# Expert tile prefetch: slot rows loaded four tiles ahead, with each tile's gate weight and scatter index copied into small side buffers

A Trainium2 kernel in raw Bass, reviewed for correctness before it was run.

## The reference

~~~python
import numpy as np
import jax
import jax.numpy as jnp
def _softmax(x, axis=-1):
    return jax.nn.softmax(x, axis=axis)
def _gelu(x):
    return jax.nn.gelu(x, approximate=True)
def _silu(x):
    return jax.nn.silu(x)
def _sigmoid(x):
    return jax.nn.sigmoid(x)
def _layernorm(x, axis=-1, eps=1e-05):
    m = jnp.mean(x, axis=axis, keepdims=True)
    v = jnp.var(x, axis=axis, keepdims=True)
    return (x - m) / jnp.sqrt(v + eps)
def _scatter_add(tgt, idx, src, axis=0):
    return tgt.at[idx].add(src)
def _segment_sum(src, seg, n):
    return jax.ops.segment_sum(src, seg, n)
kernel_name = 'mk_prb_d2_jaxref_r8_03e24e'
def setup_inputs(seed: int=0):
    np.random.seed(seed)
    _w = jnp.asarray
    def _L0_attn_setup():
        import jax, jax.numpy as jnp
        import numpy as np
        EMBED = 128
        HEADS = 16
        HEAD_DIM = EMBED // HEADS
        key = jax.random.key(seed)
        ks = jax.random.split(key, 9)
        s = 1.0 / np.sqrt(EMBED)
        x = jax.random.normal(ks[0], (2, 256, EMBED), dtype=jnp.float32)
        Wq = jax.random.uniform(ks[1], (EMBED, EMBED), jnp.float32, -s, s)
        bq = jax.random.uniform(ks[2], (EMBED,), jnp.float32, -s, s)
        Wk = jax.random.uniform(ks[3], (EMBED, EMBED), jnp.float32, -s, s)
        bk = jax.random.uniform(ks[4], (EMBED,), jnp.float32, -s, s)
        Wv = jax.random.uniform(ks[5], (EMBED, EMBED), jnp.float32, -s, s)
        bv = jax.random.uniform(ks[6], (EMBED,), jnp.float32, -s, s)
        Wo = jax.random.uniform(ks[7], (EMBED, EMBED), jnp.float32, -s, s)
        bo = jax.random.uniform(ks[8], (EMBED,), jnp.float32, -s, s)
        return {'x': x, 'Wq': Wq, 'bq': bq, 'Wk': Wk, 'bk': bk, 'Wv': Wv, 'bv': bv, 'Wo': Wo, 'bo': bo}
    _L0_attn_in = _L0_attn_setup()
    def _L0_ffn_setup():
        import jax, jax.numpy as jnp
        import numpy as np
        HIDDEN_SIZE = 128
        NUM_EXPERTS = 8
        MOE_INTERMEDIATE_SIZE = 176
        NUM_EXPERTS_PER_TOK = 2
        SHARED_EXPERT_INTERMEDIATE_SIZE = 352
        B, T = (2, 128)
        W_SCALE = 0.02
        key = jax.random.key(seed)
        ks = jax.random.split(key, 8)
        H, E, I, SI = (HIDDEN_SIZE, NUM_EXPERTS, MOE_INTERMEDIATE_SIZE, SHARED_EXPERT_INTERMEDIATE_SIZE)
        return {'x': jax.random.normal(ks[0], (B, T, H), jnp.float32), 'gate_w': jax.random.normal(ks[1], (E, H), jnp.float32) * W_SCALE, 'experts_gate_up': jax.random.normal(ks[2], (E, 2 * I, H), jnp.float32) * W_SCALE, 'experts_down': jax.random.normal(ks[3], (E, H, I), jnp.float32) * W_SCALE, 'shared_gate_w': jax.random.normal(ks[4], (SI, H), jnp.float32) * W_SCALE, 'shared_up_w': jax.random.normal(ks[5], (SI, H), jnp.float32) * W_SCALE, 'shared_down_w': jax.random.normal(ks[6], (H, SI), jnp.float32) * W_SCALE, 'shared_expert_gate_w': jax.random.normal(ks[7], (1, H), jnp.float32) * W_SCALE}
    _L0_ffn_in = _L0_ffn_setup()
    def _L1_attn_setup():
        import jax, jax.numpy as jnp
        import numpy as np
        import math
        NUM_HEADS = 8
        EMB = 128
        HEAD_DIM = 128
        B, T = (1, 512)
        def sinusoidal_pe(T, d, dtype=jnp.float32):
            pos = jnp.arange(T, dtype=dtype)[:, None]
            inv_freq = jnp.exp(-math.log(10000.0) * jnp.arange(0, d, 2, dtype=dtype) / d)
            ang = pos * inv_freq[None, :]
            pe = jnp.zeros((T, d), dtype=dtype)
            pe = pe.at[:, 0::2].set(jnp.sin(ang))
            pe = pe.at[:, 1::2].set(jnp.cos(ang))
            return pe
        key = jax.random.key(seed)
        ks = jax.random.split(key, 6)
        s = lambda fan_in: 1.0 / math.sqrt(fan_in)
        x = jax.random.normal(ks[0], (B, T, EMB), dtype=jnp.float32)
        Wq = jax.random.normal(ks[1], (EMB, NUM_HEADS * HEAD_DIM), dtype=jnp.float32) * s(EMB)
        bq = jax.random.normal(ks[2], (NUM_HEADS * HEAD_DIM,), dtype=jnp.float32) * s(EMB)
        Wkv = jax.random.normal(ks[3], (EMB, 2 * HEAD_DIM), dtype=jnp.float32) * s(EMB)
        bkv = jax.random.normal(ks[4], (2 * HEAD_DIM,), dtype=jnp.float32) * s(EMB)
        Wo = jax.random.normal(ks[5], (NUM_HEADS * HEAD_DIM, EMB), dtype=jnp.float32) * s(NUM_HEADS * HEAD_DIM)
        return {'x': x, 'Wq': Wq, 'bq': bq, 'Wkv': Wkv, 'bkv': bkv, 'Wo': Wo}
    _L1_attn_in = _L1_attn_setup()
    def _L1_ffn_setup():
        import jax, jax.numpy as jnp
        import numpy as np
        NUM_EXPERTS = 8
        IN_FEATURES = 128
        HIDDEN_FEATURES = 512
        GATE_DIM = 16
        EPS = 0.0001
        key = jax.random.key(seed)
        ks = jax.random.split(key, 7)
        hidden_states = jax.random.normal(ks[0], (1, 256, IN_FEATURES), dtype=jnp.float32)
        wg_red = jax.random.normal(ks[1], (GATE_DIM, IN_FEATURES), dtype=jnp.float32) * 0.02
        wg = jax.random.normal(ks[2], (NUM_EXPERTS, GATE_DIM), dtype=jnp.float32)
        w1 = jax.random.uniform(ks[3], (NUM_EXPERTS, IN_FEATURES, HIDDEN_FEATURES), dtype=jnp.float32)
        b1 = jax.random.uniform(ks[4], (NUM_EXPERTS, HIDDEN_FEATURES), dtype=jnp.float32)
        w2 = jax.random.uniform(ks[5], (NUM_EXPERTS, HIDDEN_FEATURES, IN_FEATURES), dtype=jnp.float32)
        b2 = jax.random.uniform(ks[6], (NUM_EXPERTS, IN_FEATURES), dtype=jnp.float32)
        return {'hidden_states': hidden_states, 'wg_red': wg_red, 'wg': wg, 'w1': w1, 'b1': b1, 'w2': w2, 'b2': b2}
    _L1_ffn_in = _L1_ffn_setup()
    _d = {'L0_attn_x': _L0_attn_in['x'], 'L0_attn_Wq': _L0_attn_in['Wq'], 'L0_attn_bq': _L0_attn_in['bq'], 'L0_attn_Wk': _L0_attn_in['Wk'], 'L0_attn_bk': _L0_attn_in['bk'], 'L0_attn_Wv': _L0_attn_in['Wv'], 'L0_attn_bv': _L0_attn_in['bv'], 'L0_attn_Wo': _L0_attn_in['Wo'], 'L0_attn_bo': _L0_attn_in['bo'], 'L0_ffn_gate_w': _L0_ffn_in['gate_w'], 'L0_ffn_experts_gate_up': _L0_ffn_in['experts_gate_up'], 'L0_ffn_experts_down': _L0_ffn_in['experts_down'], 'L0_ffn_shared_gate_w': _L0_ffn_in['shared_gate_w'], 'L0_ffn_shared_up_w': _L0_ffn_in['shared_up_w'], 'L0_ffn_shared_down_w': _L0_ffn_in['shared_down_w'], 'L0_ffn_shared_expert_gate_w': _L0_ffn_in['shared_expert_gate_w'], 'L1_attn_Wq': _L1_attn_in['Wq'], 'L1_attn_bq': _L1_attn_in['bq'], 'L1_attn_Wkv': _L1_attn_in['Wkv'], 'L1_attn_bkv': _L1_attn_in['bkv'], 'L1_attn_Wo': _L1_attn_in['Wo'], 'L1_ffn_wg_red': _L1_ffn_in['wg_red'], 'L1_ffn_wg': _L1_ffn_in['wg'], 'L1_ffn_w1': _L1_ffn_in['w1'], 'L1_ffn_b1': _L1_ffn_in['b1'], 'L1_ffn_w2': _L1_ffn_in['w2'], 'L1_ffn_b2': _L1_ffn_in['b2']}
    _x0 = _d['L0_attn_x']
    _d['L0_attn_x'] = jax.random.normal(jax.random.fold_in(jax.random.key(seed), 1), (8, 256, 128), dtype=_x0.dtype)
    del _x0
    return _d
def reference(L0_attn_x, L0_attn_Wq, L0_attn_bq, L0_attn_Wk, L0_attn_bk, L0_attn_Wv, L0_attn_bv, L0_attn_Wo, L0_attn_bo, L0_ffn_gate_w, L0_ffn_experts_gate_up, L0_ffn_experts_down, L0_ffn_shared_gate_w, L0_ffn_shared_up_w, L0_ffn_shared_down_w, L0_ffn_shared_expert_gate_w, L1_attn_Wq, L1_attn_bq, L1_attn_Wkv, L1_attn_bkv, L1_attn_Wo, L1_ffn_wg_red, L1_ffn_wg, L1_ffn_w1, L1_ffn_b1, L1_ffn_w2, L1_ffn_b2):
    def _L0_attn_ref(x, Wq, bq, Wk, bk, Wv, bv, Wo, bo):
        import jax, jax.numpy as jnp
        import numpy as np
        EMBED = 128
        HEADS = 16
        HEAD_DIM = EMBED // HEADS
        B, S, E = x.shape
        H, D = (HEADS, HEAD_DIM)
        def proj(W, b):
            return (x @ W + b).reshape(B, S, H, D).transpose(0, 2, 1, 3)
        q, k, v = (proj(Wq, bq), proj(Wk, bk), proj(Wv, bv))
        scores = jnp.einsum('bhsd,bhtd->bhst', q, k) / jnp.sqrt(jnp.float32(D))
        attn = jax.nn.softmax(scores, axis=-1)
        out = jnp.einsum('bhst,bhtd->bhsd', attn, v)
        out = out.transpose(0, 2, 1, 3).reshape(B, S, E)
        return out @ Wo + bo
    def _L0_ffn_ref(x, gate_w, experts_gate_up, experts_down, shared_gate_w, shared_up_w, shared_down_w, shared_expert_gate_w):
        import jax, jax.numpy as jnp
        import numpy as np
        HIDDEN_SIZE = 128
        NUM_EXPERTS = 8
        MOE_INTERMEDIATE_SIZE = 176
        NUM_EXPERTS_PER_TOK = 2
        SHARED_EXPERT_INTERMEDIATE_SIZE = 352
        B, T = (2, 128)
        W_SCALE = 0.02
        Bx, Tx, H = x.shape
        E = gate_w.shape[0]
        I = experts_down.shape[2]
        x_flat = x.reshape(Bx * Tx, H)
        logits = x_flat @ gate_w.T
        scores = jax.nn.softmax(logits, axis=-1)
        _, topk_ids = jax.lax.top_k(scores, NUM_EXPERTS_PER_TOK)
        in_topk = jax.nn.one_hot(topk_ids, E, dtype=x.dtype).sum(axis=1)
        w = scores * in_topk
        gu = jnp.einsum('nh,eih->nei', x_flat, experts_gate_up)
        g, u = (gu[..., :I], gu[..., I:])
        h = jax.nn.silu(g) * u
        expert_out = jnp.einsum('nei,ehi->neh', h, experts_down)
        out = jnp.einsum('neh,ne->nh', expert_out, w)
        shared = jax.nn.silu(x_flat @ shared_gate_w.T) * (x_flat @ shared_up_w.T) @ shared_down_w.T
        shared_weight = jax.nn.sigmoid(x_flat @ shared_expert_gate_w.T)
        out = out + shared_weight * shared
        return out.reshape(Bx, Tx, H)
    def _L1_attn_ref(x, Wq, bq, Wkv, bkv, Wo):
        import jax, jax.numpy as jnp
        import numpy as np
        import math
        NUM_HEADS = 8
        EMB = 128
        HEAD_DIM = 128
        B, T = (1, 512)
        def sinusoidal_pe(T, d, dtype=jnp.float32):
            pos = jnp.arange(T, dtype=dtype)[:, None]
            inv_freq = jnp.exp(-math.log(10000.0) * jnp.arange(0, d, 2, dtype=dtype) / d)
            ang = pos * inv_freq[None, :]
            pe = jnp.zeros((T, d), dtype=dtype)
            pe = pe.at[:, 0::2].set(jnp.sin(ang))
            pe = pe.at[:, 1::2].set(jnp.cos(ang))
            return pe
        Bsz, Tlen, E = x.shape
        q = (x @ Wq + bq).reshape(Bsz, Tlen, NUM_HEADS, HEAD_DIM)
        kv = x @ Wkv + bkv
        k, v = (kv[..., :HEAD_DIM], kv[..., HEAD_DIM:])
        q = jnp.transpose(q, (0, 2, 1, 3))
        pe = sinusoidal_pe(Tlen, HEAD_DIM, x.dtype)
        q = q + pe[None, None, :, :]
        k = k + pe[None, :, :]
        scale = 1.0 / math.sqrt(HEAD_DIM)
        scores = jnp.einsum('bhqd,bkd->bhqk', q, k) * scale
        causal = jnp.tril(jnp.ones((Tlen, Tlen), dtype=bool))
        scores = jnp.where(causal[None, None, :, :], scores, jnp.finfo(scores.dtype).min)
        probs = jax.nn.softmax(scores, axis=-1)
        attn = jnp.einsum('bhqk,bkd->bhqd', probs, v)
        out = jnp.transpose(attn, (0, 2, 1, 3)).reshape(Bsz, Tlen, NUM_HEADS * HEAD_DIM)
        return out @ Wo
    def _L1_ffn_ref(hidden_states, wg_red, wg, w1, b1, w2, b2):
        import jax, jax.numpy as jnp
        import numpy as np
        NUM_EXPERTS = 8
        IN_FEATURES = 128
        HIDDEN_FEATURES = 512
        GATE_DIM = 16
        EPS = 0.0001
        b, t, c = hidden_states.shape
        x = hidden_states.reshape(-1, c)
        xr = x @ wg_red.T
        wg_unit = wg / jnp.maximum(jnp.linalg.norm(wg, axis=1, keepdims=True), EPS)
        logits = xr @ wg_unit.T
        gates = jax.nn.softmax(logits, axis=1)
        indices_s = jnp.argmax(gates, axis=1)
        scores = jnp.max(gates, axis=1)
        E = wg.shape[0]
        out = jnp.zeros_like(x)
        for e in range(E):
            mask = (indices_s == e).astype(x.dtype)[:, None]
            h = jax.nn.gelu(x @ w1[e] + b1[e], approximate=False)
            out = out + mask * (h @ w2[e] + b2[e])
        out = out * scores[:, None]
        return out.reshape(b, t, c)
    x = L0_attn_x
    xn = _layernorm(x, axis=-1)
    x = x + _L0_attn_ref(xn, L0_attn_Wq, L0_attn_bq, L0_attn_Wk, L0_attn_bk, L0_attn_Wv, L0_attn_bv, L0_attn_Wo, L0_attn_bo) + _L0_ffn_ref(xn, L0_ffn_gate_w, L0_ffn_experts_gate_up, L0_ffn_experts_down, L0_ffn_shared_gate_w, L0_ffn_shared_up_w, L0_ffn_shared_down_w, L0_ffn_shared_expert_gate_w)
    xn = _layernorm(x, axis=-1)
    x = x + _L1_attn_ref(xn, L1_attn_Wq, L1_attn_bq, L1_attn_Wkv, L1_attn_bkv, L1_attn_Wo) + _L1_ffn_ref(xn, L1_ffn_wg_red, L1_ffn_wg, L1_ffn_w1, L1_ffn_b1, L1_ffn_w2, L1_ffn_b2)
    return x
_drawn_inputs = setup_inputs
def setup_inputs(seed=0):
    import zlib
    import numpy as np
    out = dict(_drawn_inputs(seed))
    spreads = {}
    factors = {'L0_attn_Wq': 6.35,
     'L0_attn_bq': 8.0,
     'L0_attn_Wk': 6.14,
     'L0_attn_bk': 8.0,
     'L0_attn_Wv': 4.221,
     'L0_attn_bv': 2.757,
     'L0_attn_Wo': 3.345,
     'L0_attn_bo': 3.145,
     'L0_ffn_gate_w': 8.0,
     'L0_ffn_experts_gate_up': 8.0,
     'L0_ffn_experts_down': 8.0,
     'L0_ffn_shared_gate_w': 8.0,
     'L0_ffn_shared_up_w': 8.0,
     'L0_ffn_shared_down_w': 8.0,
     'L0_ffn_shared_expert_gate_w': 8.0,
     'L1_attn_Wq': 8.0,
     'L1_attn_bq': 8.0,
     'L1_attn_Wkv': 8.0,
     'L1_attn_bkv': 8.0,
     'L1_attn_Wo': 8.0,
     'L1_ffn_b1': 8.0,
     'L1_ffn_b2': 8.0}
    for name, (base, spread) in spreads.items():
        noise = np.random.default_rng([zlib.crc32(name.encode()), seed]).standard_normal(out[name].shape)
        drawn = base * np.exp(spread * noise) if base else spread * noise
        out[name] = jnp.asarray(drawn.astype(out[name].dtype))
    for name, factor in factors.items():
        out[name] = (out[name] * factor).astype(out[name].dtype)
    return out
~~~

## The kernel before

This version passed the check below.

Parts that the change does not touch are left out, as marked.

~~~python
from contextlib import ExitStack
import concourse.bass as bass
from concourse import mybir
ALU = mybir.AluOpType
ACT = mybir.ActivationFunctionType
AX = mybir.AxisListType
F32 = mybir.dt.float32
BF16 = mybir.dt.bfloat16
F16 = mybir.dt.float16
U32 = mybir.dt.uint32
I32 = mybir.dt.int32
P = 128
B, S = 8, 256
C = S // P
NT = B * C
NTOK = NT * P
EPS_LN = 1e-5
E = 8
CREDIT = 18
H0, D0 = 16, 8
I0 = 176
SI = 352
SJ = 3
K0 = 2
T0 = 40
QPARTS = (0, 0, 1, 0, 1, 2)
KPARTS = (0, 1, 0, 2, 1, 0)
NP0 = len(QPARTS)
MROW = NP0 * D0
VC = 3 * D0 + 1
# ... lines 31 to 35 left out
GD = 16
EPS_NORM = 1e-4
NEG = -3.0e38
DUMP = K0 * NTOK
ROW = P + 2
def const_layout():
    at, out = 0, {}
    for name, n in (("ident", P), ("before", P), ("tile_before", P), ("same_expert", E), ("first", E),
                    ("steps", NT), ("tiles", T0), ("token", K0 * NT), ("dump", T0), ("mask", P), ("pe", S)):
        out[name] = (at, at + n)
        at += n
    return out, at
def build(nc, a, out):
    ctx = ExitStack()
    with ctx:
        sems = []
        def sem(name, software_dma=False):
            s = ctx.enter_context(nc.semaphore(name))
# ... lines 54 to 56 left out
        def sb(name, shape, dt=F32):
            return ctx.enter_context(nc.sbuf_tensor("sb_" + name, shape, dt))
# ... lines 59 to 64 left out
        psum = ctx.enter_context(nc.psum_tensor("psum", [P, 8, 512], F32))
# ... lines 66 to 80 left out
        xn = [sb(f"xn{k}", [P, C, P]) for k in range(2)]
        xT = [sb(f"xT{k}", [P, S]) for k in range(2)]
        st = sb("st", [P, NT, 6])
        mv = sb("mv", [P, NT, 2])
# ... lines 85 to 113 left out
        HG = 4
# ... lines 115 to 138 left out
        qk_scr = nc.dram_tensor("qk_scr", [B, P, 3, 2, S], BF16, kind="Internal").ap()
        slots = [nc.dram_tensor(f"slots{n}", [t * P, ROW], F32, kind="Internal").ap() for n, t in ((0, T0), (1, T1))]
        ys = [nc.dram_tensor(f"ys{n}", [DUMP + T0 * P, P], F32, kind="Internal").ap() for n in range(2)]
# ... lines 142 to 227 left out
        def layer_stats(n):
            @on("vector")
            def _(v):
# ... lines 231 to 243 left out
                wait(v, s_var, n + 1)
                dve.link(v, v.tensor_tensor(rtmp[:, :], rvar[:, :], rstd[:, :], ALU.mult))
                dve.link(v, v.tensor_tensor(rtmp[:, :], rtmp[:, :], rstd[:, :], ALU.mult))
                dve.link(v, v.tensor_scalar(rtmp[:, :], rtmp[:, :], -0.5, 1.5, ALU.mult, ALU.add))
                dve.link(v, v.tensor_tensor(rstd[:, :], rstd[:, :], rtmp[:, :], ALU.mult))
            @on("scalar")
            def _(s):
                wait(s, s_var, n + 1)
                s.activation(rtmp[:, :], rvar[:, :], ACT.Sqrt).then_inc(s_std, 1)
        def normalise(v, b, k, dst_free):
            for c in range(C):
                i = b * C + c
                ins = v.tensor_scalar(xn[k][:, c, :], x_sb[:, i, :], mv[:, i, 0:1], rstd[:, at(i, 1)],
                                      ALU.subtract, ALU.mult)
            ins.then_inc(dst_free, 1)
        s_c16 = sem("s_c16")
# ... lines 260 to 286 left out
        N_ZERO = 4 + 3
# ... lines 288 to 295 left out
        N_INIT = N_ZERO + 2
# ... lines 297 to 314 left out
        B_T, B_QK, B_V, B_D = bank[0], bank[1], bank[2], bank[3]
        B_G = (bank[4], bank[5])
# ... lines 317 to 326 left out
        def _(v):
# ... lines 328 to 365 left out
            def hidden(v, b, k, j):
# ... lines 367 to 369 left out
                wait(v, s_sg, n + 1)
                v.tensor_tensor(hid_s[k][:, j, :], silu_s[buf][:, :], B_G[buf][:, S:2 * S], ALU.mult).then_inc(s_hs, 1)
            pairs(v, dve, 10, step)
        @on("gpsimd")
# ... lines 374 to 380 left out
        def _(s):
            def evacuate_xT(b, k):
                wait(s, s_tx, b + 1)
                wait(s, s_dn, b - 1)
                s.copy(xT[k][:, :], B_T[:, 0:S]).then_inc(s_xT, 1)
            evacuate_xT(0, 0)
            def silu(b, k, j):
# ... lines 388 to 404 left out
        def _(t):
# ... lines 406 to 415 left out
            def step(b, k, half):
                wait(t, s_xT, b + 1)
                wait(t, s_q32, b)
                for n in range(2):
                    mm = t.matmul(B_QK[:, n * S:(n + 1) * S], w_qkvo[:, n, :], xT[k][:, :], start=True, stop=True)
                mm.then_inc(s_qk, 1)
                wait(t, s_vp, b)
                for c in range(C):
                    x_c = xT[k][:, c * P:(c + 1) * P]
                    t.matmul(B_V[:, c * P:(c + 1) * P], x_c, w_qkvo[:, 2, :], start=True, stop=True)
                    mm = t.matmul(B_V[:, S + c * (E + 1):S + (c + 1) * (E + 1)], x_c, w_gate0[:, :], start=True, stop=True)
# ... lines 427 to 429 left out
                for j in range(SJ):
                    n, buf = chunk(b, k, j)
                    wait(t, s_hs, n - 1)
                    for u in range(2):
                        mm = t.matmul(B_G[buf][:, u * S:(u + 1) * S], w_sgu[:, u, j, :], xT[k][:, :], start=True, stop=True)
                    mm.then_inc(s_g, 1)
                wait(t, s_hs, (b + 1) * SJ)
# ... lines 437 to 469 left out
        posf = sb("posf", [P, NT])
        pos = sb("pos", [P, K0, NT], U32)
        sig = sb("sig", [P, NT])
        def routing(n, picks, T):
            B_RANK, B_TOT, B_CNT = bank[6], bank[7], bank[7][:, 256:256 + E]
            def per_tile(ap):
                return ap.unsqueeze(2).broadcast_to([P, NT, E])
            def per_expert(ap):
                return ap.unsqueeze(1).broadcast_to([P, NT, E])
            @on("vector")
            def _(v):
# ... lines 481 to 492 left out
                dve.link(v, v.reciprocal(gm[:, :], gm[:, :]))
                dve.link(v, v.tensor_tensor(gates[:, :, :], gates[:, :, :], per_tile(gm[:, :]), ALU.mult))
                src = gates
                for j in range(picks):
                    dve.link(v, v.tensor_reduce(wk[:, j, :], src[:, :, :], AX.X, ALU.max))
                    dve.link(v, v.tensor_tensor(cand[:, :, :], src[:, :, :], per_tile(wk[:, j, :]), ALU.is_equal))
                    dve.link(v, v.tensor_tensor(cand[:, :, :], cand[:, :, :], per_expert(cst("first")), ALU.mult))
                    dve.link(v, v.tensor_reduce(gm[:, :], cand[:, :, :], AX.X, ALU.max))
                    dve.link(v, v.tensor_tensor(pick[j][:, :, :], cand[:, :, :], per_tile(gm[:, :]), ALU.is_equal))
                    if j + 1 < picks:
                        dve.link(v, v.scalar_tensor_tensor(out=g2[:, :, :], in0=pick[j][:, :, :], scalar=-2.0,
                                                           in1=gates[:, :, :], op0=ALU.mult, op1=ALU.add))
                        src = g2
                if picks == 2:
                    ins = v.tensor_tensor(both16[:, :, :], pick[0][:, :, :], pick[1][:, :, :], ALU.add)
# ... lines 508 to 514 left out
                dve.link(v, v.tensor_tensor(stepcmp[:, :, :], counts[:, :].unsqueeze(2).broadcast_to([P, E, NT]),
                                            cst("steps").unsqueeze(1).broadcast_to([P, E, NT]), ALU.is_gt))
                dve.link(v, v.tensor_reduce(ntile[:, :], stepcmp[:, :, :], AX.X, ALU.add))
                dve.link(v, v.tensor_scalar(start_[:, :], ntile[:, :], 0.0, 1.0, ALU.mult, ALU.add))
                dve.link(v, v.tensor_tensor_scan(cum[:, :], start_[:, :], ntile[:, :], 0.0, ALU.mult, ALU.add))
                dve.link(v, v.tensor_tensor(start_[:, :], cum[:, :], ntile[:, :], ALU.subtract))
                dve.link(v, v.tensor_scalar(start_[:, :], start_[:, :], float(P), None, ALU.mult))
                dve.link(v, v.tensor_tensor(g2[:, :, :], bank[6][:, 0:P].rearrange("p (i e) -> p i e", e=E),
                                            per_expert(start_[:, :]), ALU.add))
                for j in range(picks):
                    dve.link(v, v.tensor_tensor(cand[:, :, :], g2[:, :, :], pick[j][:, :, :], ALU.mult))
                    dve.link(v, v.tensor_reduce(posf[:, :], cand[:, :, :], AX.X, ALU.add))
                    dve.link(v, v.tensor_copy(pos[:, j, :], posf[:, :]))
# ... lines 528 to 548 left out
            def _(g):
                wait(g, s_route, n + 1)
                wait_dma(g, s_slot_init, N_INIT)
                for j in range(picks):
                    if j:
                        wait_scatter(g, s_scat[n], NT * j)
                    pool.inc(g.tensor_copy(xr[:, :, P], wk[:, j, :]))
                    pool.inc(g.tensor_copy(xr[:, :, P + 1].bitcast(U32), cst("token")[:, j * NT:(j + 1) * NT].bitcast(U32)))
                    pool.sync(g)
                    for i in range(NT):
                        g.indirect_dma_start(out=slots[n], out_offset=bass.IndirectOffsetOnAxis(ap=pos[:, j, i:i + 1], axis=0),
                                             in_=xr[:, i, :], in_offset=None).then_inc(s_scat[n], 16)
        s_scat = [sem(f"s_scat{n}", software_dma=True) for n in range(2)]
        s_lg = sem("s_lg")
# ... lines 563 to 579 left out
        NG = H0 // HG
        NU = H0 // 2 * C
# ... lines 582 to 596 left out
        B_PV, B_M = bank[6], bank[7]
# ... lines 598 to 608 left out
        def _(sp):
            wait(sp, s_edge, 6)
            for k in range(2):
                sp.dma_start(stK[k][MROW:MROW + 3, :, :].rearrange("p h s -> p (h s)"), edge[3:6, :]).then_inc(s_init_st, 16)
            def load(b, k, half):
                wait_dma(sp, s_qst[k], half + 1)
                wait(sp, s_s2, (b - 1) * NG * C)
                z = stQ[k][MROW:MROW + 3, :, :].rearrange("p h s -> p (h s)")
                sp.dma_start(z, edge[0:3, :]).then_inc(s_stk[k], 16)
                src = qk_scr[b].rearrange("(h d) t z s -> t z d h s", d=D0)
                for g in range(NP0):
                    sp.dma_start(stQ[k][g * D0:(g + 1) * D0, :, :], src[QPARTS[g], 0]).then_inc(s_stk[k], 16)
                    sp.dma_start(stK[k][g * D0:(g + 1) * D0, :, :], src[KPARTS[g], 1]).then_inc(s_stk[k], 16)
            def maxima(b, k):
                wait(sp, s_mp, b + 1)
                for t in range(3):
                    for c in range(C):
                        sp.dma_start(stQ[k][MROW + t:MROW + t + 1, :, c * P:(c + 1) * P],
                                     mp[c * H0:(c + 1) * H0, t, :]).then_inc(s_m[k], 16)
            load(0, 0, 0)
            load(1, 1, 0)
            maxima(0, 0)
            def step(b, k, half):
# ... lines 632 to 634 left out
                if not (isinstance(b, int) and b + 2 >= B):
                    load(b + 2, k, half + 1)
            pairs(sp, None, 0, step)
        N_STK, N_M = 1 + 2 * NP0, 3 * C
        UNITS = ((0, 4), (4, 10), (10, 16), (16, 16))
# ... lines 640 to 685 left out
                    mm = t.transpose(B_M[:, sc * P:(sc + 1) * P], onorm[:, sc, :], ident)
                mm.then_inc(s_ot, 1)
                wait(t, s_oT, b + 1)
                for sc in range(C):
                    mm = t.matmul(B_M[:, sc * P:(sc + 1) * P], oT[:, sc, :], w_qkvo[:, 3, :], start=True, stop=True)
                mm.then_inc(s_wo, 1)
            for u in range(NU):
                scores_max(0, 0, 0, u)
            turn_maxima(0, 0)
            def step(b, k, half):
                nhalf = half + k
                for g in range(NG):
                    scores(b, k, half, g)
                    if g == 3 and not is_last(b):
                        turn_maxima(b + 1, 1 - k)
                    if not is_last(b):
                        for u in range(*UNITS[g]):
                            scores_max(b + 1, 1 - k, nhalf, u)
                    if g:
                        values(b, g - 1)
                values(b, NG - 1)
                project(b)
            pairs(t, None, 0, step)
        @on("scalar")
        def _(s):
            def step(b, k, half):
                for g in range(NG):
                    for c in range(C):
                        n = (b * NG + g) * C + c
                        wait(s, s_s2, n + 1)
                        wait(s, s_pl, n - 1)
                        s.activation(p32[c][:, :, :].rearrange("p h s -> p (h s)"),
                                     B_S2[c].rearrange("p n s -> p (n s)"), ACT.Exp, scale=SCALE0)
                        wait(s, s_pv, b * NG + g - 1)
                        s.activation(ph[g % 2][c][:, :, :].rearrange("p h s -> p (h s)"),
                                     B_S2[c].rearrange("p n s -> p (n s)"), ACT.Exp, scale=SCALE0).then_inc(s_p, 1)
            pairs(s, None, 0, step)
        @on("vector")
        def _(v):
            def maximum(b, k, u):
                hp, c = divmod(u, C)
                wait(v, s_s1, b * NU + u + 1)
                if u == 0:
                    wait(v, s_mt, b - 1)
                v.tensor_reduce(mx[k][:, c, 2 * hp:2 * hp + 2], B_S1[u % 2].rearrange("p (n s) -> p n s", n=2), AX.X,
                                ALU.max).then_inc(s_mx, 1)
            def maxima_parts(b):
                wait(v, s_mt, b + 1)
                m = B_M[0:C * H0, 0:P]
                dve.link(v, v.tensor_copy(mp[:, 0, :], m))
                dve.link(v, v.tensor_tensor(mr[:, :], m, mp[:, 0, :], ALU.subtract))
                dve.link(v, v.tensor_copy(mp[:, 1, :], mr[:, :]))
                v.tensor_tensor(mp[:, 2, :], mr[:, :], mp[:, 1, :], ALU.subtract).then_inc(s_mp, 1)
            def low_part(b, g, c):
                n = (b * NG + g) * C + c
                wait(v, s_p, n + 1)
                wait(v, s_pv, b * NG + g - 1)
                v.tensor_tensor(pl[g % 2][c][:, :, :], p32[c][:, :, :], ph[g % 2][c][:, :, :], ALU.subtract).then_inc(s_pl, 1)
            def divide(b, g):
                wait(v, s_pv, b * NG + g + 1)
                pv = B_PV[:, 0:C * HG * VC].rearrange("p (n q) -> p n q", q=VC)
                dve.inc(v.tensor_reduce(o8[:, :, :], pv[:, :, 0:3 * D0].rearrange("p n (t d) -> p n d t", t=3), AX.X, ALU.add))
                dve.link(v, v.reciprocal(den[:, :], pv[:, :, 3 * D0]))
                if g == 0:
                    wait(v, s_ot, b)
                for sc in range(C):
                    ins = v.tensor_tensor(
                        onorm[:, sc, g * HG * D0:(g + 1) * HG * D0].rearrange("p (n d) -> p n d", d=D0),
                        o8[:, sc * HG:(sc + 1) * HG, :],
                        den[:, sc * HG:(sc + 1) * HG].unsqueeze(2).broadcast_to([P, HG, D0]), ALU.mult)
                ins.then_inc(s_on, 1)
                wait(v, s_on, b * NG + g + 1)
            for u in range(NU):
                maximum(0, 0, u)
            maxima_parts(0)
            def step(b, k, half):
                for g in range(NG):
                    u0, u1 = UNITS[g]
                    mid = (u0 + u1) // 2
                    if not is_last(b):
                        for u in range(u0, mid):
                            maximum(b + 1, 1 - k, u)
                    low_part(b, g, 0)
                    if g == 3 and not is_last(b):
                        wait_dma(v, s_m[k], (half + 1) * N_M)
                        maxima_parts(b + 1)
                    if not is_last(b):
                        for u in range(mid, u1):
                            maximum(b + 1, 1 - k, u)
                    low_part(b, g, 1)
                    if g:
                        divide(b, g - 1)
                divide(b, NG - 1)
                wait(v, s_ot, b + 1)
                v.tensor_copy(oT[:, :, :].rearrange("p c n -> p (c n)"), B_M[:, 0:C * P]).then_inc(s_oT, 1)
                wait(v, s_wo, b + 1)
                tiles = at(b * C, C)
                v.tensor_tensor(x_sb[:, tiles, :], B_M[:, 0:C * P].rearrange("p (c n) -> p c n", c=C), x_sb[:, tiles, :],
                                ALU.add).then_inc(s_x1, 1)
            pairs(v, dve, 2 * (3 + 2 * NG), step)
        @on("sync")
        def _(sp):
            wait(sp, s_pv, B * NG)
            wait(sp, s_pl, B * NG * C)
            sp.dma_start(w_up1[:, :, :], a["w1"].rearrange("e p n -> p e n")).then_inc(s_exp1, 16)
            for c in range(4):
                sp.dma_start(w_dn1[:, c, :, :], a["w2"].rearrange("e (c p) n -> c p e n", p=P)[c]).then_inc(s_exp1, 16)
            sp.dma_start(b_up1[:, :, :].rearrange("p e n -> p (e n)"), row_bcast(a["b1"])).then_inc(s_exp1, 16)
            sp.dma_start(b_dn1[:, :, :].rearrange("p e n -> p (e n)"), row_bcast(a["b2"])).then_inc(s_exp1, 16)
        xs = [sb(f"xs{r}", [P, ROW]) for r in range(4)]
        xsT = [sb(f"xsT{k}", [P, P]) for k in range(2)]
        act_t = [sb(f"act_t{k}", [P, HID1]) for k in range(2)]
        hid = [sb(f"hid{k}", [P, HID1]) for k in range(2)]
        hidT = [sb(f"hidT{k}", [P, HID1]) for k in range(2)]
        y = [sb(f"y{r}", [P, P]) for r in range(4)]
        y0 = [sb(f"yb{r}", [P, P]) for r in range(2)]
        names = ("tx", "xT", "up", "ac", "hd", "ht", "hT", "dn", "y")
        def experts(n, T):
            q = {m: sem(f"e{n}_{m}") for m in names}
            q_part = sem(f"e{n}_part")
            q_ld = [sem(f"e{n}_ld{r}") for r in range(4)]
            q_sc = [sem(f"e{n}_sc{r}", software_dma=True) for r in range(4)]
            KC = 2 if n == 0 else 4
            B_X, B_G2, B_H, B_Y = bank[0:2], bank[2:4], bank[4:6], bank[6:8]
            def steps(eng, chain, k, step):
                for t in range(0, 4):
                    step(t, t, 0)
                def body(i):
                    for r in range(4):
                        step(i * 4 + 4 + r, r, i + 1)
                if chain is None:
                    with eng.Fori(0, T // 4 - 2) as i:
                        body(i)
                else:
                    chain.loop(eng, T // 4 - 2, k, body)
                for t in range(T - 4, T + 2):
                    step(t, t % 4, t // 4)
            def ring(r, turn, d):
                return (r + d) % 4, turn + (r + d) // 4
            def has(t):
                return not isinstance(t, int) or 0 <= t < T
            @on("sync")
            def _(sp):
                wait_scatter(sp, s_scat[n], NT * (K0 if n == 0 else 1))
                def load(t, r, turn):
                    if has(t):
                        wait_scatter(sp, q_sc[r], turn)
                        sp.dma_start(xs[r][:, :], slots[n][at(t * P, P), :]).then_inc(q_ld[r], 16)
                load(0, 0, 0)
                steps(sp, None, 0, lambda t, r, turn: load(t + 1, *ring(r, turn, 1)))
            def expert(eng, t):
                return nc.values_load(te[0:1, at(t, 1)],
                                      engines=[eng.engine], min_val=0, max_val=E - 1)
            @on("tensor")
            def _(pe):
                wait_dma(pe, s_exp0 if n == 0 else s_exp1, N_EXP0 if n == 0 else N_EXP1)
                wait(pe, s_x1 if n == 0 else s_x2, B)
                def turn_x(t, r, turn):
                    if has(t):
                        wait_dma(pe, q_ld[r], turn + 1)
                        wait(pe, q["xT"], t - 1)
                        pe.transpose(B_X[r % 2][:, 0:P], xs[r][:, 0:P], ident).then_inc(q["tx"], 1)
                def step(t, r, turn):
                    turn_x(t + 1, *ring(r, turn, 1))
                    e = expert(pe, t) if has(t) else None
                    e_down = expert(pe, t - 2) if has(t - 2) else None
                    if has(t):
                        k = r % 2
                        wait(pe, q["xT"], t + 1)
                        wait(pe, q["hd"] if n == 0 else q["ac"], t - 1)
                        if n == 0:
                            pe.matmul(B_G2[k][:, 0:2 * I0], xsT[k][:, :], w_gu0[:, e, :], start=True, stop=True).then_inc(q["up"], 1)
                        else:
                            pe.matmul(B_G2[k][:, :], xsT[k][:, :], w_up1[:, e, :], start=True, stop=True).then_inc(q["up"], 1)
                    if has(t - 1):
                        k = (r - 1) % 2
                        wait(pe, q["hd"], t)
                        wait(pe, q["hT"], t - 2)
                        for j in range(KC):
                            mm = pe.transpose(B_H[k][:, j * P:(j + 1) * P], hid[k][:, j * P:(j + 1) * P], ident)
                        mm.then_inc(q["ht"], 1)
                    if has(t - 2):
                        k = r % 2
                        wait(pe, q["hT"], t - 1)
                        wait(pe, q["y"], t - 3)
                        for j in range(KC):
                            w = w_dn0[:, e_down, j, :] if n == 0 else w_dn1[:, j, e_down, :]
                            mm = pe.matmul(B_Y[k][:, 0:P], hidT[k][:, j * P:(j + 1) * P], w, start=(j == 0), stop=(j == KC - 1))
                        mm.then_inc(q["dn"], 1)
                turn_x(0, 0, 0)
                steps(pe, None, 0, step)
            @on("scalar")
            def _(s):
                def take_x(t, r):
                    if has(t):
                        wait(s, q["tx"], t + 1)
                        wait(s, q["up"], t - 1)
                        s.copy(xsT[r % 2][:, :], B_X[r % 2][:, 0:P]).then_inc(q["xT"], 1)
                def step(t, r, turn):
                    take_x(t + 1, (r + 1) % 4)
                    if has(t):
                        k = r % 2
                        if n == 0:
                            wait(s, q["up"], t + 1)
                            wait(s, q["hd"], t - 1)
                            s.activation(act_t[k][:, 0:I0], B_G2[k][:, 0:I0], ACT.Silu).then_inc(q["ac"], 1)
                        else:
                            wait(s, q["ac"], t + 1)
                            wait(s, q["ht"], t - 1)
                            s.activation(hid[k][:, :], act_t[k][:, :], ACT.Gelu).then_inc(q["hd"], 1)
                    if has(t - 1):
                        k = (r - 1) % 2
                        wait(s, q["ht"], t)
                        wait(s, q["dn"], t - 2)
                        s.copy(hidT[k][:, 0:KC * P], B_H[k][:, 0:KC * P]).then_inc(q["hT"], 1)
                take_x(0, 0)
                steps(s, None, 0, step)
            @on("vector")
            def _(v):
                wait(v, s_route, n + 1)
                if n == 0:
                    for k in range(2):
                        dve.link(v, v.memset(hid[k][:, I0:2 * P], 0.0))
                def step(t, r, turn):
                    e = expert(v, t) if n and has(t) else None
                    e_down = expert(v, t - 2) if n and has(t - 2) else None
                    if has(t):
                        k = r % 2
                        wait(v, q["up"], t + 1)
                        if n == 0:
                            wait(v, q["ac"], t + 1)
                            wait(v, q["ht"], t - 1)
                            v.tensor_tensor(hid[k][:, 0:I0], act_t[k][:, 0:I0], B_G2[k][:, I0:2 * I0], ALU.mult).then_inc(q["hd"], 1)
                        else:
                            wait(v, q["hd"], t - 1)
                            v.tensor_tensor(act_t[k][:, :], B_G2[k][:, :], b_up1[:, e, :], ALU.add).then_inc(q["ac"], 1)
                    if has(t - 2):
                        rr, _ = ring(r, turn, -2)
                        wait(v, q["dn"], t - 1)
                        src = B_Y[r % 2][:, 0:P]
                        if n:
                            dve.link(v, v.tensor_tensor(y0[r % 2][:, :], src, b_dn1[:, e_down, :], ALU.add))
                            src = y0[r % 2][:, :]
                        v.tensor_scalar(y[rr][:, :], src, xs[rr][:, P:P + 1], None, ALU.mult).then_inc(q["y"], 1)
                steps(v, dve, 4 if n else 0, step)
            @on("gpsimd")
            def _(g):
                def step(t, r, turn):
                    if has(t - 2):
                        rr, _ = ring(r, turn, -2)
                        wait(g, q["y"], t - 1)
                        g.sem_inc(q_part, 1)
                        g.indirect_dma_start(out=ys[n], out_offset=bass.IndirectOffsetOnAxis(
                            ap=xs[rr][:, P + 1:P + 2].bitcast(U32), axis=0), in_=y[rr][:, :], in_offset=None).then_inc(q_sc[rr], 16)
                steps(g, None, 0, step)
            return q_sc
        s_x2 = sem("s_x2")
        @on("vector")
        def _(v):
            wide = [P, NT, P]
            dve.sync(v)
            wait(v, s_x1, B)
            dve.link(v, v.tensor_tensor(side[:, :, :], side[:, :, :], sig[:, :].unsqueeze(2).broadcast_to(wide), ALU.mult))
            dve.link(v, v.tensor_tensor(side[:, :, :], side[:, :, :], bo_row[:, :].unsqueeze(1).broadcast_to(wide), ALU.add))
            dve.link(v, v.tensor_tensor(x_sb[:, :, :], x_sb[:, :, :], side[:, :, :], ALU.add))
        s_sc0 = experts(0, T0)
        s_side = sem("s_side")
        @on("sync")
        def _(sp):
            for q in s_sc0:
                wait_scatter(sp, q, T0 // 4)
            for j, dst in ((0, side[:, :, :]), (1, xnT1[:, :].rearrange("p (i d) -> p i d", d=P))):
                sp.dma_start(dst, ys[0][j * NTOK:(j + 1) * NTOK, :].rearrange("(i p) d -> p i d", p=P)).then_inc(s_side, 16)
        @on("vector")
        def _(v):
            wait_dma(v, s_side, 2)
            dve.link(v, v.tensor_tensor(x_sb[:, :, :], x_sb[:, :, :], side[:, :, :], ALU.add))
            dve.link(v, v.tensor_tensor(x_sb[:, :, :], x_sb[:, :, :], xnT1[:, :].rearrange("p (i d) -> p i d", d=P), ALU.add))
        s_xn1 = sem("s_xn1")
        s_xr1 = sem("s_xr1")
        s_tx1 = sem("s_tx1")
        s_xT1 = sem("s_xT1")
        s_xnT = sem("s_xnT")
        s_red = sem("s_red")
        s_redT = sem("s_redT")
        s_lgm = sem("s_lgm")
        s_wg = sem("s_wg")
        s_wgt = sem("s_wgt")
        redT = [bench.take("attention", [S], partitions=GD) for k in range(2)]
        B_RED, B_LG = bank[1], bank[2]
        @on("vector")
        def _(v):
            wait_dma(v, s_w1, N_W1)
            dve.link(v, v.tensor_tensor(wg1s[:, :], wg1[:, :], wg1[:, :], ALU.mult))
            dve.link(v, v.tensor_reduce(wgn[:, 0:1], wg1s[:, :], AX.X, ALU.add))
            v.tensor_scalar(wgn[:, 0:1], wgn[:, 0:1], EPS_NORM * EPS_NORM, None, ALU.max).then_inc(s_wg, 1)
            wait(v, s_wg, 2)
            dve.link(v, v.reciprocal(wgn[:, 1:2], wgn[:, 1:2]))
            for a_, b_ in ((0, 1), (2, 1)):
                dve.link(v, v.tensor_tensor(wgn[:, 2:3], wgn[:, a_:a_ + 1], wgn[:, b_:b_ + 1], ALU.mult))
            dve.link(v, v.tensor_scalar(wgn[:, 2:3], wgn[:, 2:3], -0.5, 1.5, ALU.mult, ALU.add))
            dve.link(v, v.tensor_tensor(wgn[:, 1:2], wgn[:, 1:2], wgn[:, 2:3], ALU.mult))
            v.tensor_scalar(wg1s[:, :], wg1[:, :], wgn[:, 1:2], None, ALU.mult).then_inc(s_wg, 1)
            wait(v, s_wgt, 1)
            v.tensor_copy(wgT[:, :], B_LG[0:GD, 0:E]).then_inc(s_wg, 1)
        @on("scalar")
        def _(s):
            wait(s, s_wg, 1)
            s.activation(wgn[:, 1:2], wgn[:, 0:1], ACT.Sqrt).then_inc(s_wg, 1)
        @on("tensor")
        def _(t):
            wait(t, s_wg, 3)
            for q in s_sc0:
                wait_scatter(t, q, T0 // 4)
            t.transpose(B_LG[0:GD, 0:E], wg1s[:, :], ident[0:E, 0:E]).then_inc(s_wgt, 1)
        layer_stats(1)
        @on("vector")
        def _(v):
            normalise(v, 0, 0, s_xn1)
            def step(b, k, half):
                if not is_last(b):
                    wait(v, s_tx1, b)
                    wait(v, s_xr1, b)
                    normalise(v, b + 1, 1 - k, s_xn1)
                wait(v, s_lgm, b + 1)
                v.tensor_copy(lg[:, at(b * C, C), 0:E], B_LG[:, 0:C * E].rearrange("p (c e) -> p c e", c=C)).then_inc(s_lg, 1)
            pairs(v, None, 0, step)
        @on("gpsimd")
        def _(g):
            wait_scatter(g, s_scat[0], NT * K0)
            def step(b, k, half):
                wait(g, s_xn1, b + 1)
                g.tensor_copy(xr[:, at(b * C, C), 0:P], xn[k][:, :, :]).then_inc(s_xr1, 1)
                wait(g, s_xT1, b + 1)
                g.tensor_copy(xnT1[:, at(b * S, S)], xT[k][:, :]).then_inc(s_xnT, 1)
            pairs(g, None, 0, step)
        @on("scalar")
        def _(s):
            def take_xT(b, k):
                wait(s, s_tx1, b + 1)
                wait(s, s_red, b - 1)
                wait(s, s_xnT, b - 1)
                s.copy(xT[k][:, :], B_T[:, 0:S]).then_inc(s_xT1, 1)
            take_xT(0, 0)
            def step(b, k, half):
                wait(s, s_red, b + 1)
                wait(s, s_lgm, b - 1)
                s.copy(redT[k][:, :], B_RED[0:GD, 0:S]).then_inc(s_redT, 1)
                if not is_last(b):
                    take_xT(b + 1, 1 - k)
            pairs(s, None, 0, step)
        @on("tensor")
        def _(t):
            def turn(b, k):
                wait(t, s_xn1, b + 1)
                wait(t, s_xT1, b)
                for c in range(C):
                    mm = t.transpose(B_T[:, c * P:(c + 1) * P], xn[k][:, c, :], ident)
                mm.then_inc(s_tx1, 1)
            turn(0, 0)
            wait(t, s_wg, 4)
            def step(b, k, half):
                wait(t, s_xT1, b + 1)
                wait(t, s_redT, b)
                t.matmul(B_RED[0:GD, 0:S], w_red1[:, :], xT[k][:, :], start=True, stop=True).then_inc(s_red, 1)
                if not is_last(b):
                    turn(b + 1, 1 - k)
                wait(t, s_redT, b + 1)
                wait(t, s_lg, b)
# ... lines 1055 to 1073 left out
        LEFT = P + S
# ... lines 1075 to 1085 left out
        B_Q, B_S, B_TT, B_O, B_W = bank[0:2], bank[2:4], bank[4:6], bank[6], bank[7]
        TURNS = (slice(0, P), slice(P, 2 * P), slice(2 * P, 3 * P))
# ... lines 1088 to 1118 left out
        def _(t):
# ... lines 1120 to 1134 left out
            def scores(b, k, h, H):
# ... lines 1136 to 1142 left out
                t.matmul(o[:, 2 * P:LEFT], ident16[:, :], mask16[:, :], start=False, stop=True).then_inc(s_S, 1)
            def turn(b, k, h, H):
                wait(t, s_Pn, H + 1)
                wait(t, s_PT, H - 1)
# ... lines 1147 to 1166 left out
            keys_values(0, 0)
            heads(t, None, 0, ((4, values), (3, turn), (1, scores), (0, queries)), ((5, last_project), (6, next_keys_values)))
            project(B - 1, 1)
        @on("vector")
        def _(v):
# ... lines 1172 to 1176 left out
            def maxima(b, k, h, H):
# ... lines 1178 to 1181 left out
                wait(v, s_P, H - 3)
                v.tensor_scalar(negmax[h % 4][:, :], rowmax[h % 2][:, :], -SCALE1, None, ALU.mult).then_inc(s_nm, 1)
            def divide(b, k, h, H):
                wait(v, s_P, H + 1)
                r = h % 4
                dve.link(v, v.reciprocal(rowsum[r][:, :], rowsum[r][:, :]))
                v.tensor_scalar(prob[r][:, 0:P], prob[r][:, 0:P], rowsum[r][:, 0:1], None, ALU.mult)
                v.tensor_scalar(prob[r][:, P:LEFT], prob[r][:, P:LEFT], rowsum[r][:, 1:2], None, ALU.mult).then_inc(s_Pn, 1)
            def take_T(b, k, h, H):
                wait(v, s_T, H + 1)
# ... lines 1192 to 1273 left out
def constants():
# ... lines 1275 to 1284 left out
    put("first", E - np.arange(E)[None, :])
    put("steps", P * np.arange(NT)[None, :])
    put("tiles", np.arange(T0)[None, :])
    token = (np.arange(K0 * NT)[None, :] * P + r[:, None]).astype(np.uint32)
# ... lines 1289 to 1298 left out
def kernel(**inputs):
# ... lines 1300 to 1321 left out
    aps = {k: nc.dram_tensor(k, v.shape, mybir.dt.from_np(v.dtype), kind="ExternalInput").ap() for k, v in arrays.items()}
    out = nc.dram_tensor("out", (NTOK, P), F32, kind="ExternalOutput").ap()
# ... lines 1324 to 1327 left out
~~~

## The change

The expert phase should release an `xs` row buffer as soon as its tile has been transposed, instead of holding it until that tile's scatter has landed. The vector engine copies the two trailing columns (gate weight and destination index) into a four-deep ring `ends`, and the weighting and scatter read from there. The sync engine then refills `xs[r]` once the transpose (`tx`) and the copy (`en`) of its previous tile are done. The vector engine takes over the wait for the old scatter before it reuses `ends[r]` and `y[r]`.

~~~diff
--- before.py
+++ after.py
@@ -792,15 +792,16 @@
                 sp.dma_start(w_dn1[:, c, :, :], a["w2"].rearrange("e (c p) n -> c p e n", p=P)[c]).then_inc(s_exp1, 16)
             sp.dma_start(b_up1[:, :, :].rearrange("p e n -> p (e n)"), row_bcast(a["b1"])).then_inc(s_exp1, 16)
             sp.dma_start(b_dn1[:, :, :].rearrange("p e n -> p (e n)"), row_bcast(a["b2"])).then_inc(s_exp1, 16)
         xs = [sb(f"xs{r}", [P, ROW]) for r in range(4)]
+        ends = [sb(f"ends{r}", [P, 2]) for r in range(4)]
         xsT = [sb(f"xsT{k}", [P, P]) for k in range(2)]
         act_t = [sb(f"act_t{k}", [P, HID1]) for k in range(2)]
         hid = [sb(f"hid{k}", [P, HID1]) for k in range(2)]
         hidT = [sb(f"hidT{k}", [P, HID1]) for k in range(2)]
         y = [sb(f"y{r}", [P, P]) for r in range(4)]
         y0 = [sb(f"yb{r}", [P, P]) for r in range(2)]
-        names = ("tx", "xT", "up", "ac", "hd", "ht", "hT", "dn", "y")
+        names = ("tx", "en", "xT", "up", "ac", "hd", "ht", "hT", "dn", "y")
         def experts(n, T):
             q = {m: sem(f"e{n}_{m}") for m in names}
             q_part = sem(f"e{n}_part")
             q_ld = [sem(f"e{n}_ld{r}") for r in range(4)]
@@ -826,14 +827,16 @@
                 return not isinstance(t, int) or 0 <= t < T
             @on("sync")
             def _(sp):
                 wait_scatter(sp, s_scat[n], NT * (K0 if n == 0 else 1))
-                def load(t, r, turn):
+                def load(t, r):
                     if has(t):
-                        wait_scatter(sp, q_sc[r], turn)
+                        wait(sp, q["tx"], t - 3)
+                        wait(sp, q["en"], t - 3)
                         sp.dma_start(xs[r][:, :], slots[n][at(t * P, P), :]).then_inc(q_ld[r], 16)
-                load(0, 0, 0)
-                steps(sp, None, 0, lambda t, r, turn: load(t + 1, *ring(r, turn, 1)))
+                for t in range(4):
+                    load(t, t)
+                steps(sp, None, 0, lambda t, r, turn: load(t + 4, r))
             def expert(eng, t):
                 return nc.values_load(te[0:1, at(t, 1)],
                                       engines=[eng.engine], min_val=0, max_val=E - 1)
             @on("tensor")
@@ -909,8 +912,11 @@
                 def step(t, r, turn):
                     e = expert(v, t) if n and has(t) else None
                     e_down = expert(v, t - 2) if n and has(t - 2) else None
                     if has(t):
+                        wait_dma(v, q_ld[r], turn + 1)
+                        wait_scatter(v, q_sc[r], turn)
+                        v.tensor_copy(ends[r][:, :].bitcast(U32), xs[r][:, P:P + 2].bitcast(U32)).then_inc(q["en"], 1)
                         k = r % 2
                         wait(v, q["up"], t + 1)
                         if n == 0:
                             wait(v, q["ac"], t + 1)
@@ -921,23 +927,25 @@
                             v.tensor_tensor(act_t[k][:, :], B_G2[k][:, :], b_up1[:, e, :], ALU.add).then_inc(q["ac"], 1)
                     if has(t - 2):
                         rr, _ = ring(r, turn, -2)
                         wait(v, q["dn"], t - 1)
+                        wait(v, q["en"], t - 1)
                         src = B_Y[r % 2][:, 0:P]
                         if n:
                             dve.link(v, v.tensor_tensor(y0[r % 2][:, :], src, b_dn1[:, e_down, :], ALU.add))
                             src = y0[r % 2][:, :]
-                        v.tensor_scalar(y[rr][:, :], src, xs[rr][:, P:P + 1], None, ALU.mult).then_inc(q["y"], 1)
+                        v.tensor_scalar(y[rr][:, :], src, ends[rr][:, 0:1], None, ALU.mult).then_inc(q["y"], 1)
                 steps(v, dve, 4 if n else 0, step)
             @on("gpsimd")
             def _(g):
                 def step(t, r, turn):
                     if has(t - 2):
                         rr, _ = ring(r, turn, -2)
+                        wait(g, q["en"], t - 1)
                         wait(g, q["y"], t - 1)
                         g.sem_inc(q_part, 1)
                         g.indirect_dma_start(out=ys[n], out_offset=bass.IndirectOffsetOnAxis(
-                            ap=xs[rr][:, P + 1:P + 2].bitcast(U32), axis=0), in_=y[rr][:, :], in_offset=None).then_inc(q_sc[rr], 16)
+                            ap=ends[rr][:, 1:2].bitcast(U32), axis=0), in_=y[rr][:, :], in_offset=None).then_inc(q_sc[rr], 16)
                 steps(g, None, 0, step)
             return q_sc
         s_x2 = sem("s_x2")
         @on("vector")
~~~

## The check

The check is the build for the chip, then a run in the instruction-level simulator with its race detector on. The run must end, and the outputs must be finite and agree with the reference within bounds. The ways it can end:

A. it passes
B. a data race: two accesses to the same memory (SBUF, PSUM or DRAM) that nothing orders, a PSUM bank conflict among them
C. a semaphore race: a wait that different increments can meet, or an increment or clear that is not ordered with a wait and can change what the wait sees
D. deadlock or hang: instructions wait on each other for ever, whether the build finds the cycle, the simulator stops, or the run times out
E. NaN or inf turns up in an output or on the way
F. wrong values: finite, but they differ from the reference by more than the check allows
G. a read of memory that was never written or still holds another tile's data, or an access out of bounds
H. the build refuses the kernel: no space, an operand or instruction that the hardware rules do not allow, or a check of the builder such as low-precision accumulation
I. the chip stops the program with an error

## The review, before the run

**`xs[r]` refilled by DMA.** Its readers are now the PE transpose (columns 0:P) and the vector copy (P:P+2).
- Load of tile t waits for `tx` and `en` at `t - 3`. Tile t-4 is the (t-3)th increment of each, so both readers have finished.
- Weighting and scatter no longer touch `xs`.

**`q_ld[r]`.** PE and vector both wait for `turn + 1`. The next load on the slot needs `tx` and `en` of this tile, and each is incremented after its engine's own `q_ld` wait. Two loads never share the semaphore in flight, so no wait can be met by a wrong increment.

**`ends[r]`.**
- Written by vector at tile t, after `wait_scatter(v, q_sc[r], turn)`. With t = 4·turn + r, exactly `turn` scatters have used the slot, the last for tile t-4. That scatter followed `y`, so the weighting read is also done.
- Vector reads it back two steps later after `wait(v, q["en"], t - 1)`, the right count for tile t-2. The Trainium skill's VectorE page says the per-op DRAIN does not make a same-engine read-after-write safe, and that a semaphore is one of the things that remove the stale read.
- GpSimd waits for `en` and `y` at `t - 1`.

**`y[rr]`.** The old protection came through the load's scatter wait. Vector now waits for scatter t-6 at step t-2, before writing `y` for tile t-2 at step t. Scatter t still follows completion of scatter t-4, so `q_sc` keeps one DMA in flight per slot.

**Other rings.** `xsT`, `act_t`, `hid`, `hidT`, `y0`, `B_X`, `B_G2`, `B_H` and `B_Y` have their own waits (`xT`, `up`, `hd`, `ac`, `ht`, `hT`, `dn`, `y`). None relied on the removed sync wait.

**Trip counts.**
- The prologue loads tiles 0..3. `steps` calls `load(t + 4, r)` for t = 0..3, giving tiles 4..7.
- The loop has i up to T/4-3, so t reaches T-5 and the load reaches T-1.
- The tail has t+4 ≥ T and `has` drops it. For T0 = 40 that is tiles 0..39 once each.
- Slot index is preserved because 4 mod 4 = 0. No dynamic row exceeds T·P.

**Deadlock.** Vector step t waits for scatter t-4. That needs `y(t-4)`, issued at vector step t-2. Load t needs `tx(t-4)` and `en(t-4)`. PE reaches `turn_x(t+1)` needing load t+1, hence only `en(t-3)`. Every edge that guards the reuse of a buffer points to an older tile.

**Chain counting.** `steps(v, dve, 4 if n else 0, step)` stays right because the new copy increments `en` and does not use `dve`.

**Layer 0 to layer 1.** Sync waits on all of `s_sc0` before later loads. Vector waits on `s_side`, whose DMAs sync issues after those scatters. Reuse of `xs`, `ends` and `y` with turn 0 is therefore ordered.

**Numerics, the least trusted place.** `v.tensor_copy(ends[r][:, :].bitcast(U32), xs[r][:, P:P + 2].bitcast(U32))` moves an fp32 weight as an integer. The VectorE page says integers are converted through fp32 and are exact only below 2^24.
- The index is a few thousand, so it is exact.
- Weight bits lie below 2^30. If rounded, the error is at most 32 in the bit pattern, about 4e-6 relative, and no NaN or sign change can arise.
- With layer-0 expert output of order 1, that shifts layer-1 router logits by about 1e-7. A flipped argmax is very unlikely.
- The same page's trick of copying bf16 data as int32 suggests the move may even be exact.

**Build.** `ends` adds 8 bytes per partition four times, and there are two more semaphores. The bitcast slices and register-valued waits have the same form as ones already accepted. Remaining SBUF room and the bodies of `wait` and `wait_scatter` are not shown, which leaves a little doubt.

Chances: A 0.89, B 0.02, C 0.02, D 0.02, E 0.005, F 0.02, G 0.005, H 0.015, I 0.005.

Forecast: A

## The result

The version passed the check.

## Which parts matter

Each of these was run through the same check:

- the change without its part at lines 830 to 913 (from `def load(t, r, turn):`) of the kernel before: deadlocked ("DeadlockException: Deadlock detected! / simulate(): machine quiescent with 6 timeline(s) still parked — deadlock: /   core 0 I-1508: parked on SemWait { wait: SyncWait { sync_type: semaphore, id: 162, ant_name: Some("e0_tx"), wait_mode: sem_ge_imm, wait_value: Some(23), wait_reg: None }, receive_overhead_ns: 4 }")
- the change without its part at lines 929 to 929 (from `v.tensor_scalar(y[rr][:, :], src, xs[rr][:, P:P + 1], None, ALU.mult).`) of the kernel before: failed with a data race ("RaceCondition: Single-core race (core 0) / READ(sb_xs0) without proper synchronization with prior op WRITE(sb_xs0) that updates e0_ld0 to 50, but this READ only waited on e0_ld0 >= 34. The prior op is SDMA packets on HWDGE queue of SP (qSPDynamicHW) engines 0,1,2,3,4,5,6,7,8,9,10,11,12,13,14,15 (#210 on engine 0). / Prior Instruction I-923 :  SP DMACopy wait:S[e0_en]>=19 out=[dt.float32@sb_xs0_set:[[130, 128], [1, 130]]] in=[dt.float32@slots0_set+66560:[[130, 128], [1, 130]]] queue=qSPDynamicHW mode=Copy oob_is_err=True cce_op=AluOpType.bypass single_pac")
- the change without its part at lines 936 to 939 (from `wait(g, q["y"], t - 1)`) of the kernel before: failed with a data race ("RaceCondition: Single-core race (core 0) / READ(sb_xs0) without proper synchronization with prior op WRITE(sb_xs0) that updates e0_ld0 to 50, but this READ only waited on e0_ld0 >= 34. The prior op is SDMA packets on HWDGE queue of SP (qSPDynamicHW) engines 0,1,2,3,4,5,6,7,8,9,10,11,12,13,14,15 (#210 on engine 0). / Prior Instruction I-899 :  SP DMACopy wait:S[e0_en]>=19 out=[dt.float32@sb_xs0_set:[[130, 128], [1, 130]]] in=[dt.float32@slots0_set+66560:[[130, 128], [1, 130]]] queue=qSPDynamicHW mode=Copy oob_is_err=True cce_op=AluOpType.bypass single_pac")

## Why

The change holds because every reader that runs late in a tile's life has been moved off `xs[r]`. What remains on `xs[r]` is covered against the refill by the two waits in `load`.

**Early refill of `xs`.**
- The load of tile t waits for `tx` and `en` at `t - 3`, which covers tile t-4's transpose and its copy into `ends`. No other instruction in the printed code reads `xs[r]` after the change.
- Two runs confirm that both moves are needed. With the weighting still reading `xs[rr][:, P:P + 1]`, or with the scatter still taking its index from `xs[rr][:, P + 1:P + 2]`, the detector reported a READ of `sb_xs0` racing a WRITE by a sync-queue load.
- The racing load is tile 4's. Its source offset of 66560 equals 4 · 128 · 130, which is four tiles of P rows of ROW columns.
- Of tile 0's work, tile 4's load waits for the transpose and the copy only. Tile 0's weighting comes at vector step 2, and its scatter after that, so nothing held the refill back for either of them.
- The values fit an offset of 18 (`CREDIT = 18`): `e0_en` >= 19 is one copy, and 34 and 50 are one and two loads of 16. The body of `wait` is left out above, so the offset is an inference.

**The new semaphore.** Without the part with the loads and the copy, nothing increments `en`, while the waits for it remain.
- In code order, the vector engine at step 2 reaches `wait(v, q["en"], t - 1)` with value 1, and GpSimd at its step 2 reaches its own `en` wait. The copy that would have met both is gone, so this is a missing increment.
- Tile 0's scatter is then never issued. The old load of tile 4 waits for that scatter, and PE's `turn_x(4)`, called at step 3, waits for that load.
- ScalarE's `take_x(4, 0)`, also called at step 3, waits for five transposes. With the same offset that is 23, the reported `e0_tx` value. `take_x` is the only waiter on `tx` in that version, so the printed wait lies at the far end of the chain from the cause.

**Reuse of `ends` and `y`.**
- The old load's scatter wait protected `y` as well as `xs`. `wait_scatter(v, q_sc[r], turn)` takes over that job.
- At step t it covers tile t-4's scatter before `ends[r]` is written. `y` of tile t-2 is written at step t, and the wait at step t-2 has already covered tile t-6.
- Tail steps T and T+1 skip the wait, but they write slots that were waited for at steps T-2 and T-1.
- Leaving this wait out would let the copy overwrite an index that a scatter may still need, and a new `y` overwrite rows in flight. That is not run.

**Write then read on the vector engine.** `wait(v, q["en"], t - 1)` counts the copy of tile t-2 before `ends` is read. Removing only that wait is not run.

**Trips.** The prologue loads tiles 0–3 and steps 0–3 load 4–7. The loop ends at t = T-5, which loads T-1, and `has` drops the rest.

**Not settled.** The runs do not isolate the vector's `q_ld` wait, the scatter wait or the `en` waits. They also do not say whether the U32 copy of the weight is exact, only that the outputs stayed within bounds. No timing is shown, so the gain from earlier loads is unknown.

## On a chip

The Trainium skill's VectorE page says integer operands are converted to fp32 and are exact only below 2^24. The copied index is below 9216 and safe by that rule, but whether the weight's bits survive the U32 `tensor_copy` unchanged on a chip is left open. Nothing shown measures this copy or the timing of the prefetch on hardware.

## The review in hindsight

The review forecast A and was right. The deciding step was its first: "Weighting and scatter no longer touch `xs`", together with the count that tile t-4 is the (t-3)th increment of `tx` and `en`. The runs that put either reader back raced at exactly that place. Its second useful step was seeing that `y` had been protected only through the old load's scatter wait, and finding where that wait had moved.

It named the numerics as the place deserving least trust. The bound on the weight's bits is worked out soundly, but "shifts layer-1 router logits by about 1e-7" is given without arithmetic and no run shows it. The risk that the runs do show is the lifetime of `xs`, which the review had already closed.

## What to carry to other kernels

When a buffer is released earlier, list every later reader of any part of it, down to single columns and the index operand of a scatter. Here one reader left behind, on either engine, was enough for a race. Check too that each wait on a new semaphore has its increment in the code, and when a deadlock is reported, trace back from the printed wait, since it may be several engines away from the missing increment.
